# A change to a kernel

A Trainium2 kernel in raw Bass. Each change is traced through the code before it is run; then its result is given, and at the end why.

## The kernel

This version passes the check below. Parts that the changes do not touch are left out, as marked.

~~~python
from contextlib import ExitStack
import numpy as np
import concourse.bass as bass
from concourse import mybir
ACT = mybir.ActivationFunctionType
ALU = mybir.AluOpType
AX = mybir.AxisListType.X
F32 = mybir.dt.float32
F32R = mybir.dt.float32r
BF16 = mybir.dt.bfloat16
I32 = mybir.dt.int32
U32 = mybir.dt.uint32
P = 128
BATCH, SQ, SK, D = 16, 512, 1601, 256
HEADS, HD = 16, 16
GROUP = 4
NG = HEADS // GROUP
STEPS = BATCH * NG
WINDOW = 64
KC = D // P
QT = SQ // P
TOKENS = BATCH * SQ
TILES = TOKENS // P
# ... lines 24 to 27 left out
EXPERTS, TOPK, HID = 8, 2, 1024
# ... lines 29 to 41 left out
class Space:
# ... lines 43 to 45 left out
    def sb(self, name, shape, dt=F32):
        return self.ctx.enter_context(self.nc.sbuf_tensor(f"{self.stage}_{name}", shape, dt))
    def ps(self, name, shape, dt=F32):
# ... lines 49 to 53 left out
    def sems(self, name, n):
        return [self.sem(f"{name}{i}") for i in range(n)]
class Ring:
# ... lines 57 to 63 left out
    def full(self, name, n):
        return n * self.per_pass + self.names.index(name) + 1
    def before(self, name, n):
        k = self.names.index(name)
        same = [i for i in range(self.per_pass) if i % self.banks == k % self.banks]
        earlier = [i for i in same if i < k]
# ... lines 70 to 77 left out
def at_least(eng, sem, value):
    if not (isinstance(value, int) and value <= 0):
        eng.wait_ge(sem, value)
# ... lines 81 to 114 left out
def chain_link(eng, sem, base):
    count = [0]
    def link(ins):
        count[0] += 1
        ins.then_inc(sem, 1)
# ... lines 120 to 143 stand in the diff
        ones = s.sb("ones", [P, 64])
# ... lines 145 to 150 stand in the diff
        rest = [s.sb(f"rest{u}", [P, SQ]) for u in range(UNITS)]
        parts = [[s.sb(f"parts{i}{u}", [P, PART, SQ], BF16) for u in range(UNITS)] for i in range(2)]
        v0 = [s.sb(f"v0{i}", [P, QT, D]) for i in range(2)]
        xn = [s.sb(f"xn{i}", [P, QT, D]) for i in range(2)]
        xnT = [s.sb(f"xnT{i}", [P, KC, SQ]) for i in range(2)]
# ... lines 156 to 158 left out
        const_in, mask_in = s.sem("const_in"), s.sem("mask_in")
        ctx_in, x_rd = s.sems("ctx_in", BUFS), s.sems("x_in", BUFS)
        full, read = s.sem("full"), s.sem("read")
        t_full, t_read = s.sem("t_full"), s.sem("t_read")
        zero_set, half_set, ones_set, ones_out = (
            s.sem("zero_set"), s.sem("half_set"), s.sem("ones_set"), s.sem("ones_out"))
        xbuf_zeroed, dump_in, dump_set = s.sems("xbuf_zeroed", 2), s.sem("dump_in"), s.sem("dump_set")
# ... lines 166 to 187 stand in the diff
                sp.dma_start(t[:, :], d[k]).then_inc(const_in, 16)
            for h in range(2):
                sp.dma_start(bv0[:, h, :], d["bv0"].partition_broadcast(P)).then_inc(const_in, 16)
            sp.dma_start(cos[:, :], d["cos"]).then_inc(const_in, 16)
            sp.dma_start(sin[:, :], d["sin"]).then_inc(const_in, 16)
# ... lines 193 to 197 left out
            def store_parts(n, u):
                sp.wait_ge(low_done[u], n + 1)
                rows = d["k0" if u < 2 else "q0"].rearrange("(b g) r (h k) -> b g (r h) k", g=NG, h=GROUP)[n]
# ... lines 201 to 204 left out
            for n in range(BATCH):
                if n > 0:
                    store_parts(n - 1, 2)
# ... lines 208 to 214 stand in the diff
                if n == 0:
                    sp.wait_ge(rows_done, 2)
                    sp.dma_start(d["bias1"], bias[:, :]).then_inc(rows_out, 16)
# ... lines 218 to 220 left out
            for i in range(2):
                for u in range(UNITS):
# ... lines 223 to 226 left out
        def _(pool):
# ... lines 228 to 232 left out
            def power(n):
                pool.wait_ge(var_done, n + 1)
                nc.gpsimd.tensor_tensor(rstd[:, :], var_eps[:, :], minus_half[:, :], ALU.pow).then_inc(rstd_done, 1)
            def zero_rows(k):
                t, rows = zero[k % 2], slice(k * ZROWS, (k + 1) * ZROWS)
                at_least(pool, xbuf_zeroed[k % 2], 16 * (k // 2))
# ... lines 239 to 249 stand in the diff
                                        ALU.subtract).then_inc(low_done[u], 1)
            power(0)
            pool.wait_ge(ones_set, 1)
# ... lines 253 to 267 stand in the diff
                    pool.wait_ge(zero_set, 2)
# ... lines 269 to 276 stand in the diff
                pool.wait_ge(xbuf_zeroed[i], 16 * ((ZEROS + 1 - i) // 2))
# ... lines 278 to 283 stand in the diff
                    act.wait_ge(parts_out[n % 2][u], 32 * (n // 2))
                nc.scalar.copy(parts[n % 2][u][:, 0, :], whole[u][:, :]).then_inc(high_done[u], 1)
            def mid(n, u):
                act.wait_ge(rest_done[u], n + 1)
                nc.scalar.copy(parts[n % 2][u][:, 1, :], rest[u][:, :]).then_inc(mid_done[u], 1)
            def read_turned(n):
# ... lines 290 to 311 stand in the diff
        def _(dve):
            def measure(n):
                dve.wait_ge(x_rd[n % BUFS], 16 * (n // BUFS + 1))
                for i in range(QT):
                    ins = nc.vector.bn_stats(stats[:, i, :], x_in[n % BUFS][:, i, :])
                ins.then_inc(stats_done, 1)
                dve.wait_ge(stats_done, n + 1)
                for i in range(QT):
                    ins = nc.vector.bn_aggr(mv[:, i, :], stats[:, i, :])
                ins.then_inc(mean_done, 1)
                dve.wait_ge(mean_done, n + 1)
                nc.vector.tensor_scalar(var_eps[:, :], mv[:, :, 1], EPS, None, ALU.add).then_inc(var_done, 1)
            def centre(n):
# ... lines 325 to 327 left out
                for i in range(QT):
                    ins = nc.vector.tensor_scalar(xn[n % 2][:, i, :], x_in[n % BUFS][:, i, :], mv[:, i, 0:1],
                                                  rstd[:, i:i + 1], ALU.subtract, ALU.mult)
                ins.then_inc(xn_done, 1)
            def rest_of(n, u):
                dve.wait_ge(high_done[u], n + 1)
                if n > 0:
# ... lines 335 to 356 stand in the diff
                                            ALU.add).then_inc(read, 1)
            for n in range(2):
                measure(n)
# ... lines 360 to 390 stand in the diff
                for c in range(KC):
                    at_least(pe, t_read, KC * (n - 1) + c + 1)
# ... lines 393 to 427 stand in the diff
        self.n = i * 4 + k
        self.slot, self.par = k % 4, k % 2
        self.turn = i + k // 4
# ... lines 431 to 440 left out
class Eighth:
    def __init__(self, i, k):
        self.i, self.k = i, k
        self.n = i * 8 + k
        self.slot, self.par, self.group = k % 8, k % 2, k % GROUP
        self.turn, self.batch = i + k // 8, i * 2 + k // GROUP
# ... lines 447 to 451 left out
def window_attention(nc, d):
# ... lines 453 to 455 left out
    HQ = GROUP * QT
# ... lines 457 to 459 left out
    UNITS = GROUP
# ... lines 461 to 485 left out
    with ExitStack() as ctx:
        sp_ = Space(nc, ctx, "win")
        sb, ps = sp_.sb, sp_.ps
# ... lines 489 to 505 left out
        sem, sems = sp_.sem, sp_.sems
        const_in, ones_in, pads_set, zeros_set = sem("const_in"), sem("ones_in"), sem("pads_set"), sem("zeros_set")
        stack_in, shift_in = sems("stack_in", STACKS), sems("shift_in", STACKS)
# ... lines 509 to 514 left out
        attn_out = sems("attn_out", 2)
# ... lines 516 to 520 left out
        def _(sp):
# ... lines 522 to 525 left out
            def load(s):
# ... lines 527 to 529 left out
                for parts in (3, 2, 1):
                    rows = parts * HD
                    sp.dma_start(k[at:at + rows, :, :], src[0:rows].rearrange("r (h k) -> r h k", h=GROUP)).then_inc(into, 16)
                    at += rows
                at = 0
                for part, times in ((0, 3), (1, 2), (2, 1)):
                    for _ in range(times):
                        sp.dma_start(q[at:at + HD, :, :].rearrange("r h k -> r (h k)"),
                                     srq[part * HD:(part + 1) * HD]).then_inc(into, 16)
# ... lines 539 to 546 left out
            def window(s, first, left):
                if not first:
                    sp.wait_ge(score_full, UNITS * s.n)
                    sp.sem_inc(carry, 1)
# ... lines 551 to 562 left out
        def _(pool):
            for i in range(2):
                nc.gpsimd.memset(vaug[i][:, :, :, :], 0.0).then_inc(pads_set, 1)
                pool.wait_ge(pads_set, 2 * i + 1)
                nc.gpsimd.memset(vaug[i][:, :, :, HD:HD + 1], 1.0).then_inc(pads_set, 1)
            pool.wait_ge(pads_set, 4)
            def place_values(s):
                pool.wait_ge(value_in, 16 * (s.batch + 1))
                pool.sem_inc(place_start, 1)
# ... lines 572 to 581 left out
        def _(act):
# ... lines 583 to 596 left out
            def window(s, first, left):
                for h in range(GROUP):
                    act.wait_ge(score_full, UNITS * s.n + h + 1)
# ... lines 600 to 609 left out
        def _(dve):
# ... lines 611 to 613 left out
            def item(kind, s, j, number, bank):
                dve.wait_ge(item_full, number + 1)
                if kind == "turn":
                    if not (isinstance(s.n, int) and s.n < 2):
                        b = s.plus(-2)
                        dve.wait_ge(shift_in[b.slot], 16 * (b.turn + 1))
                    nc.vector.tensor_copy(shiftT[s.par][:, :], item_bank[bank][:, :].bitcast(BF16)[:, 0:P]).then_inc(item_read, 1)
# ... lines 621 to 646 left out
        def _(pe):
            pe.wait_ge(const_in, 32)
            def item(kind, s, j, number, bank):
                at_least(pe, item_read, number - 2)
                ps = item_bank[bank]
# ... lines 652 to 656 left out
                if j == 0:
                    pe.wait_ge(stack_in[s.slot], 16 * STACK_DMAS * (s.turn + 1))
# ... lines 659 to 666 left out
            def scores(s, h):
                at_least(pe, exp_done, UNITS * s.n + h - 1)
                ps = score[h % 2]
# ... lines 670 to 678 left out
            def values(s, kt):
                if kt == 0:
                    pe.wait_ge(vaug_done, s.n + 1)
                    at_least(pe, value_read, s.n)
                    pe.wait_ge(exp_done, UNITS * s.n + UNITS)
                for h in range(GROUP):
                    a, z = kt * P, min(kt * P + SPAN, SQ)
                    src = prob[h][s.par][:, kt // 2, kt % 2 * SPAN:kt % 2 * SPAN + z - a]
                    ins = nc.tensor.matmul(value[32 * h:32 * h + 32, a:z], vaug[s.par][:, kt, h, :], src,
                                           start=(kt == 0), stop=True, skip_group_check=True)
                if kt == kts - 1:
                    ins.then_inc(value_done, 1)
            for it in prologue:
                item(*it)
            def window(s, first, left):
                items = window_items(s, left)
                pe.wait_ge(shift_in[s.slot], 16 * (s.turn + 1))
# ... lines 696 to 707 left out
def full_attention(nc, d):
# ... lines 709 to 715 left out
    SCORE_BANKS = 4
# ... lines 717 to 721 left out
    CHUNKS = [(a, min(a + 512, SK)) for a in range(0, SK - 512, 512)] + [(SK - K_LAST - 1, SK)]
    LAST = len(CHUNKS) - 1
    VTILES = [[0, 1], [2, 3], [4, 5], [6, 7], [8, 9], [10], [11], [12]]
    KEY_JOBS = [[("K", c, j) for j in range(4)] for c in range(KC)]
    VALUE_JOBS = [("V", tiles, None) for tiles in VTILES]
    JOBS = [KEY_JOBS[0], VALUE_JOBS[0:4], KEY_JOBS[1], VALUE_JOBS[4:8]]
# ... lines 728 to 732 left out
    EXPS = KT * GROUP
    UNITS = EXPS + 4
# ... lines 735 to 760 left out
        for other in other_halves():
# ... lines 762 to 792 left out
    with ExitStack() as ctx:
        sp_ = Space(nc, ctx, "full")
        sb, ps = sp_.sb, sp_.ps
# ... lines 796 to 802 left out
        high = [sb(f"high{c}", [P, SK], F32R) for c in range(KC)]
# ... lines 804 to 813 left out
        ident = sb("ident", [P, P])
        sem, sems = sp_.sem, sp_.sems
        const_in, ones_in, ones_set, zeros_set = sem("const_in"), sem("ones_in"), sem("ones_set"), sem("zeros_set")
        ctx_in, keep_in, carry = sem("ctx_in"), sem("keep_in"), sem("carry")
        kept_done, high_start, high_done, low_done = sem("kept_done"), sem("high_start"), sem("high_done"), sem("low_done")
        stack_in, shift_in = sems("stack_in", 4), sems("shift_in", 4)
# ... lines 820 to 823 left out
        attn_out = sems("attn_out", 2)
        value_weights_in = sem("value_weights_in")
        CONSTS = 3
# ... lines 827 to 833 left out
        def _(sp):
# ... lines 835 to 839 left out
            sp.dma_start(bk[:, :], d["bk1"]).then_inc(const_in, 16)
            sp.dma_start(ident[:, :], d["ident"]).then_inc(const_in, 16)
# ... lines 842 to 851 left out
            sp.sem_inc(carry, 1)
            load_context(1, 1)
            sp.wait_ge(ones_in, 256)
            def load(s):
                k, q, into = kst[s.slot], qst[s.slot], stack_in[s.slot]
                c = s.slot // 2
                for half_row in range(2):
# ... lines 859 to 863 left out
                    sp.dma_start(k[m + BIAS_ROW:m + BIAS_ROW + 1, :, :],
                                 d["bias1"][s.turn].unsqueeze(0).unsqueeze(0).broadcast_to([1, 2, SK])).then_inc(into, 16)
# ... lines 866 to 931 left out
        def _(act):
            act.wait_ge(const_in, 16 * CONSTS)
            act.wait_ge(ones_set, 2)
            def read_job(number, at, what, b, vpar):
                kind, a, j = what
                act.wait_ge(score_full, number + 1)
                bank = score[number % SCORE_BANKS if isinstance(number, int) else at]
                if kind == "K":
# ... lines 940 to 943 left out
                    nc.scalar.activation(low[a][:, lo:hi], bank[:, 0:hi - lo], ACT.Identity,
                                         bias=bk[:, a:a + 1]).then_inc(score_read, 1)
# ... lines 946 to 1005 left out
        def _(pe):
# ... lines 1007 to 1010 left out
            def job(number, at, what, b, cpar):
                kind, a, j = what
                at_least(pe, score_read, number - SCORE_BANKS + 1)
                bank = score[number % SCORE_BANKS if isinstance(number, int) else at]
                if kind == "K":
                    if a == 0 and j == 0:
                        pe.wait_ge(ctx_in, 16 * (b + 1))
                    lo, hi = KEY_CHUNKS[j]
                    for kc in range(KC):
                        ins = nc.tensor.matmul(bank[:, 0:hi - lo], wk[:, kc, a * P:(a + 1) * P], ctxT[cpar][:, kc, lo:hi],
                                               start=(kc == 0), stop=(kc == KC - 1))
                    ins.then_inc(score_full, 1)
                else:
                    rows = min(P, SK - a[0] * P)
                    for i, t in enumerate(a):
                        for kc in range(KC):
                            ins = nc.tensor.matmul(bank[0:rows, i * D:(i + 1) * D], ctxT[cpar][:, kc, t * P:t * P + rows],
                                                   wv[:, kc, :], start=(kc == 0), stop=(kc == KC - 1))
                    ins.then_inc(score_full, 1)
            def item(kind, s, j, number, bank):
                at_least(pe, item_read, number - 2)
                ps = item_bank[bank]
# ... lines 1033 to 1054 left out
            def values(s, kt):
                rows = min(P, SK - kt * P)
                if kt == 0:
                    at_least(pe, value_read, s.n)
                pe.wait_ge(score_read, unit(s, "exp", GROUP * kt + GROUP - 1) + 1)
                for h in range(GROUP):
                    ins = nc.tensor.matmul(value[32 * h:32 * h + VW, :], vaug[batch_par(s)][0:rows, kt, GROUP * s.slot + h, :],
                                           prob_of(s, h, kt)[0:rows, :], start=(kt == 0), stop=(kt == KT - 1))
                ins.then_inc(value_done, 1)
# ... lines 1064 to 1096 left out
        ins = nc.vector.bn_stats(stats[:, i, :], x[:, i, :])
# ... lines 1098 to 1101 left out
        ins = nc.vector.bn_aggr(mv[:, i, :], stats[:, i, :])
# ... lines 1103 to 1107 left out
        ins = nc.vector.tensor_scalar(xn[:, i, :], x[:, i, :], mv[:, i, 0:1], rstd[:, i:i + 1],
                                      ALU.subtract, ALU.mult)
# ... lines 1110 to 1114 left out
def close_window(nc, d):
    GATES = [(g, m) for m in range(KC) for g in "fic"]
    NGATE = len(GATES)
    EARLY = 4
    BUFS = 3
    dattn = d["attn0"].rearrange("(b g) (h r) q -> b (g h) r q", g=NG, h=GROUP)
    with ExitStack() as ctx:
# ... lines 1122 to 1136 left out
        ident = s.sb("ident", [P, P])
# ... lines 1138 to 1143 left out
        c0 = s.sb("c0", [P, KC])
# ... lines 1145 to 1160 left out
        const_in, half_set, rec_in, raw_in = s.sem("const_in"), s.sem("half_set"), s.sem("rec_in"), s.sem("raw_in")
# ... lines 1162 to 1174 left out
        CONSTS, RECS = 8, 7
# ... lines 1176 to 1292 left out
        def _(dve):
# ... lines 1294 to 1304 left out
            def add(n):
                dve.wait_ge(res_ready, n + 1)
                if n >= BUFS:
                    dve.wait_ge(x_out[n % BUFS], 16 * (n // BUFS))
                for j in range(2):
                    dve.wait_ge(o_full, 2 * n + j + 1)
                    nc.vector.tensor_tensor(x[n % BUFS][:, 2 * j:2 * j + 2, :],
                                            obank[j][:, :].rearrange("p (i f) -> p i f", i=2),
                                            res[n % BUFS][:, 2 * j:2 * j + 2, :], ALU.add).then_inc(o_read, 1)
            def measure(n):
                dve.wait_ge(o_read, 2 * n + 2)
                for i in range(QT):
                    ins = nc.vector.bn_stats(stats[:, i, :], x[n % BUFS][:, i, :])
                ins.then_inc(stats_done, 1)
                dve.wait_ge(stats_done, n + 1)
                for i in range(QT):
                    ins = nc.vector.bn_aggr(mv[:, i, :], stats[:, i, :])
                ins.then_inc(mean_done, 1)
                dve.wait_ge(mean_done, n + 1)
                nc.vector.tensor_scalar(var_eps[:, :], mv[:, :, 1], EPS, None, ALU.add).then_inc(var_done, 1)
# ... lines 1325 to 1404 left out
        def _(pe):
# ... lines 1406 to 1421 left out
            def turn(n):
                pe.wait_ge(xn_done, n + 1)
                for c in range(KC):
                    at_least(pe, z_read, 2 * (n - 1) + c + 1)
                    for i in range(QT):
                        ins = nc.tensor.transpose(tbank[c][:, i * P:(i + 1) * P], xn[n % 2][:, i, c * P:(c + 1) * P], ident[:, :])
                    ins.then_inc(t_full, 1)
# ... lines 1429 to 1444 left out
            def from_x(n, k):
                g, m = GATES[k]
                job = NGATE * n + k
# ... lines 1448 to 1489 left out
def close_attention(nc, d, stage, last):
# ... lines 1491 to 1493 left out
    BUFS = 4
    with ExitStack() as ctx:
# ... lines 1496 to 1512 left out
        ident = s.sb("ident", [P, P])
# ... lines 1514 to 1520 left out
        const_in, half_set = s.sem("const_in"), s.sem("half_set")
# ... lines 1522 to 1528 left out
        CONSTS = 8
# ... lines 1530 to 1616 left out
        def _(dve):
# ... lines 1618 to 1628 left out
            def add(n):
                dve.wait_ge(res_ready, n + 1)
                if n >= BUFS:
                    dve.wait_ge(x_out[n % BUFS], 16 * (n // BUFS))
                for j in range(2):
                    dve.wait_ge(o_full, 2 * n + j + 1)
                    nc.vector.tensor_tensor(x[n % BUFS][:, 2 * j:2 * j + 2, :], obank[j][:, :, :],
                                            res[n % BUFS][:, 2 * j:2 * j + 2, :], ALU.add).then_inc(o_read, 1)
            def measure(n):
                dve.wait_ge(o_read, 2 * n + 2)
                for i in range(QT):
                    ins = nc.vector.bn_stats(stats[:, i, :], x[n % BUFS][:, i, :])
                ins.then_inc(stats_done, 1)
                dve.wait_ge(stats_done, n + 1)
                for i in range(QT):
                    ins = nc.vector.bn_aggr(mv[:, i, :], stats[:, i, :])
                ins.then_inc(mean_done, 1)
                dve.wait_ge(mean_done, n + 1)
                nc.vector.tensor_scalar(var_eps[:, :], mv[:, :, 1], EPS, None, ALU.add).then_inc(var_done, 1)
# ... lines 1648 to 1676 left out
        def _(pe):
# ... lines 1678 to 1701 left out
            def turn(n):
                pe.wait_ge(xn_done, n + 1)
                for c in range(KC):
                    at_least(pe, t_read, 2 * (n - 1) + c + 1)
                    for i in range(QT):
                        ins = nc.tensor.transpose(tbank[c][:, i * P:(i + 1) * P], xn[n % 2][:, i, c * P:(c + 1) * P], ident[:, :])
                    ins.then_inc(t_full, 1)
            def close(n):
                pe.wait_ge(t_read, 2 * n + 2)
                for j in range(ZJOBS):
                    if last:
                        at_least(pe, z_read, n - 1)
                        bank = zbank[n % 2][:, :, :].rearrange("p i f -> p (i f)")
# ... lines 1715 to 1734 left out
def open_full(nc, d):
    BUFS = 4
    with ExitStack() as ctx:
# ... lines 1738 to 1749 left out
        ident = s.sb("ident", [P, P])
        whole = [[s.sb(f"whole{i}{c}", [P, SQ]) for c in range(KC)] for i in range(2)]
# ... lines 1752 to 1755 left out
        const_in, half_set = s.sem("const_in"), s.sem("half_set")
# ... lines 1757 to 1761 left out
        CONSTS = 4
# ... lines 1763 to 1822 left out
        def _(act):
# ... lines 1824 to 1835 left out
            def read_queries(n):
                for c in range(KC):
# ... lines 1838 to 1840 left out
                    nc.scalar.activation(whole[n % 2][c][:, :], qbank[2 * (n % 2) + c][:, :], ACT.Identity,
                                         bias=bq[:, c:c + 1]).then_inc(q_read, 1)
# ... lines 1843 to 1849 left out
        def _(dve):
            def add(n):
                dve.wait_ge(h_done, n + 1)
                dve.wait_ge(x1_in[n % BUFS], 16 * (n // BUFS + 1))
                if n >= BUFS:
                    dve.wait_ge(x2_out[n % BUFS], 16 * (n // BUFS))
                nc.vector.tensor_tensor(x2[n % BUFS][:, :, :], x1[n % BUFS][:, :, :], h[n % 2][:, :, :], ALU.add).then_inc(x2_done, 1)
            def measure(n):
                dve.wait_ge(x2_done, n + 1)
                for i in range(QT):
                    ins = nc.vector.bn_stats(stats[:, i, :], x2[n % BUFS][:, i, :])
                ins.then_inc(stats_done, 1)
                dve.wait_ge(stats_done, n + 1)
                for i in range(QT):
                    ins = nc.vector.bn_aggr(mv[:, i, :], stats[:, i, :])
                ins.then_inc(mean_done, 1)
                dve.wait_ge(mean_done, n + 1)
                nc.vector.tensor_scalar(var_eps[:, :], mv[:, :, 1], EPS, None, ALU.add).then_inc(var_done, 1)
# ... lines 1868 to 1890 left out
        def _(pe):
            pe.wait_ge(const_in, 16 * CONSTS)
# ... lines 1893 to 1907 left out
def route(nc, d):
    CHOICES = TOPK * TILES
    with ExitStack() as ctx:
        s = Space(nc, ctx, "route")
        shape = [P, TILES, EXPERTS]
        both = [P, TOPK, TILES, EXPERTS]
# ... lines 1914 to 1935 left out
        to = s.sb("to", [P, TOPK, TILES])
        to_u = s.sb("to_u", [P, TILES, TOPK], U32)
        before = s.sb("before", [P, P], BF16)
        ones16 = s.sb("ones16", [P, P], BF16)
        BUFS = 4
        xn = [[s.sb(f"xn{k}{i}", [P, QT, XROW]) for i in range(BUFS)] for k in range(TOPK)]
        tail = s.sb("tail", [P, TOPK, TILES, 2])
        const_in, step = s.sem("const_in"), s.sem("step")
# ... lines 1944 to 1946 left out
        xn_in, scattered = s.sems("xn_in", BUFS), s.sems("scattered", BUFS)
        block = ctx.enter_context(nc.Block())
        @block.sync
        def _(sp):
# ... lines 1951 to 1953 left out
            sp.dma_start(before[:, :], d["before"]).then_inc(const_in, 16)
# ... lines 1955 to 1990 left out
        def _(dve):
# ... lines 1992 to 2037 left out
            turned = "p k t -> p t k"
            link(v.tensor_copy(tail[:, :, :, 1], weight[:, :, :]))
            v.tensor_copy(to_u[:, :, :], to[:, :, :].rearrange(turned)).then_inc(routed, 1)
# ... lines 2041 to 2046 left out
def experts(nc, d):
    NC = -(-SLOT_TILES // QT)
    CHUNKS = [(-(-SLOT_TILES * c // NC), -(-SLOT_TILES * (c + 1) // NC)) for c in range(NC)]
    HC = HID // P
    NY = SLOT_TILES
    RING = 4
# ... lines 2053 to 2056 left out
    with ExitStack() as ctx:
# ... lines 2058 to 2078 left out
        ident = s.sb("ident", [P, P])
        const_in, w_in, x_in = s.sem("const_in"), s.sems("w_in", 2), s.sems("x_in", 2)
# ... lines 2081 to 2084 left out
        y_out = s.sems("y_out", 2)
# ... lines 2086 to 2090 left out
        def before(n, par, c):
# ... lines 2092 to 2115 left out
        def _(sp):
            sp.dma_start(ident[:, :], d["ident"]).then_inc(const_in, 16)
            def load_weights(n, par):
                if not (isinstance(n, int) and n == 0):
                    sp.wait_ge(w_low_done, PIECES * n)
                    sp.wait_ge(y_read, NY * n + NY)
                    sp.sem_inc(carry, 1)
# ... lines 2123 to 2126 left out
            def load_rows(n, par, c):
                pg = parity(par, c)
                tiles = CHUNKS[c][1] - CHUNKS[c][0]
                if not (isinstance(n, int) and n == 0 and c < 2):
                    sp.wait_ge(t_full, (n * NC + (c - 1)) * 2)
                    sp.wait_ge(tail_read, n * NC + (c - 1))
                    sp.sem_inc(carry, 1)
# ... lines 2134 to 2145 left out
        def _(pool):
            def read_tail(n, par, c):
                pg, tiles = parity(par, c), CHUNKS[c][1] - CHUNKS[c][0]
                at_least(pool, y_out[pg], scattered_before(n, par, c, pg))
                pool.wait_ge(x_in[pg], before(n, par, c) + 16)
                pool.sem_inc(pool_carry, 1)
                nc.gpsimd.tensor_copy(to_token[pg][:, 0:tiles], x[pg][:, 0:tiles, D])
                nc.gpsimd.tensor_copy(weight[pg][:, 0:tiles], x[pg][:, 0:tiles, D + 1]).then_inc(tail_read, 1)
            def scatter(n, par, c, i):
                pg, number = parity(par, c), NY * n + CHUNKS[c][0] + i
                pool.wait_ge(y_read, number + 2 * NY + 1)
                pool.sem_inc(pool_carry, 1)
                nc.gpsimd.tensor_scalar(y[pg][:, i, :], y[pg][:, i, :], weight[pg][:, i:i + 1], None,
                                        ALU.mult).then_inc(y_weighted, 1)
                pool.wait_ge(y_weighted, number + 1)
                pool.sem_inc(pool_carry, 1)
# ... lines 2162 to 2177 left out
        def _(act):
            act.sem_inc(h_read, 4)
            def high_hidden(n, c, k):
                cols = (CHUNKS[c][1] - CHUNKS[c][0]) * P
                act.wait_ge(h_read, (n * NC + c) * HC + k + 5)
                nc.scalar.copy(h_high[:, k, 0:cols], h[k % RING][:, 0:cols]).then_inc(h_high_done, 1)
            def one(n, par, last):
                act.wait_ge(w_in[par], 32 * (n - par) + 64)
                for c, (a, z) in enumerate(CHUNKS):
                    cols = (z - a) * P
                    for k in range(HC):
                        act.wait_ge(h_full, (n * NC + c) * HC + k + 1)
                        if not (isinstance(n, int) and n == 0 and c == 0 and k < RING):
                            act.wait_ge(h_low_done, (n * NC + c) * HC + k + 1 - RING)
                        nc.scalar.activation(h[k % RING][:, 0:cols], hbank[k % 4][:, 0:cols], ACT.Gelu,
                                             bias=b1[par][:, k:k + 1]).then_inc(h_read, 1)
# ... lines 2194 to 2198 left out
        def _(dve):
            dve.sem_inc(y_read, 2 * NY)
            def split_weights(n, par, j):
# ... lines 2202 to 2204 left out
                nc.vector.tensor_copy(high[par][high_part], raw[part]).then_inc(w_high_done, 1)
# ... lines 2206 to 2223 left out
            def read_rows(n, par, c, i):
                pg, number = parity(par, c), NY * n + CHUNKS[c][0] + i
                bank = (par + CHUNKS[c][0] + i) % 2
                dve.wait_ge(y_full, number + 1)
                nc.vector.tensor_tensor(y_part[bank][:, :], ybank[bank][:, 1, :], b2[par][:, :], ALU.add).then_inc(y_part_done, 1)
                dve.wait_ge(y_part_done, number + 1)
                nc.vector.tensor_tensor(y[pg][:, i, :], ybank[bank][:, 0, :], y_part[bank][:, :], ALU.add).then_inc(y_read, 1)
# ... lines 2231 to 2249 left out
        def _(pe):
            pe.wait_ge(const_in, 16)
            def turn(n, par, c):
                pg = parity(par, c)
                pe.wait_ge(x_in[pg], before(n, par, c) + 16)
                for kc in range(KC):
                    if not (isinstance(n, int) and n == 0 and c == 0):
                        pe.wait_ge(t_read, (n * NC + (c - 1)) * 2 + kc + 1)
                    for i in range(CHUNKS[c][1] - CHUNKS[c][0]):
                        ins = nc.tensor.transpose(tbank[kc][:, i * P:(i + 1) * P], x[pg][:, i, kc * P:(kc + 1) * P], ident[:, :])
                    ins.then_inc(t_full, 1)
            def hidden(n, par, c, k):
# ... lines 2262 to 2264 left out
                for kc in range(KC):
                    high, low = (t[par][:, kc, k * P:(k + 1) * P] for t in (w1_high, w1_low))
                    nc.tensor.matmul(out, high, x_high[pg][:, kc, 0:cols], start=(kc == 0), stop=False)
                    nc.tensor.matmul(out, high, x_low[pg][:, kc, 0:cols], start=False, stop=False)
                    ins = nc.tensor.matmul(out, low, x_high[pg][:, kc, 0:cols], start=False, stop=(kc == KC - 1))
                ins.then_inc(h_full, 1)
            def rows(n, par, c, i):
                bank = ybank[(par + CHUNKS[c][0] + i) % 2]
                pe.wait_ge(y_read, NY * n + CHUNKS[c][0] + i + 2 * NY - 1)
                for hc in range(HC):
# ... lines 2275 to 2277 left out
                    nc.tensor.matmul(bank[:, :, :], h_high[:, hc, i * P:(i + 1) * P], w2_both[par][:, hc, :, :],
                                     start=(hc == 0), stop=False, skip_group_check=True)
                    ins = nc.tensor.matmul(bank[:, 0, :], h_low[:, hc, i * P:(i + 1) * P], w2_both[par][:, hc, 0, :],
                                           start=False, stop=(hc == HC - 1), skip_group_check=True)
                ins.then_inc(y_full, 1)
            turn(0, 0, 0)
            def one(n, par, last):
                pe.wait_ge(w_high_done, PIECES * n + 4)
                pe.wait_ge(w_low_done, PIECES * n + 4)
                for c, (a, z) in enumerate(CHUNKS):
# ... lines 2288 to 2290 left out
                    if not (last and c == NC - 1):
                        turn(*following(n, par, c))
                    if c == 0:
                        pe.wait_ge(w_high_done, PIECES * n + PIECES)
                        pe.wait_ge(w_low_done, PIECES * n + PIECES)
                    for i in range(z - a):
                        rows(n, par, c, i)
# ... lines 2298 to 2304 stand in the diff
    ang = np.arange(SQ, dtype=np.float32)[:, None] * freqs[None, :]
    row = [f for _ in range(2) for f in range(HD) for _ in range(GROUP)]
    cos = np.stack([np.cos(ang[:, f % half]) for f in row]).astype(np.float32)
    sin = np.stack([np.sin(ang[:, f % half]) * (-1 if f < half else 1) for f in row]).astype(np.float32)
    r, c = np.arange(P)[:, None], np.arange(P + WINDOW)[None, :]
    bf16 = mybir.dt.np(BF16)
    near = np.where((r <= c) & (c <= r + WINDOW), 0.0, OUTSIDE)
    first = np.where(c < WINDOW, OUTSIDE, near)
    outside = np.stack([np.concatenate(x, 1) for x in ((first, near), (near, near))], 1).astype(bf16)
    before = (r < np.arange(P)[None, :]).astype(bf16)
# ... lines 2315 to 2321 stand in the diff
        "dump_rows": (TOKENS + np.arange(EXPERTS * SLOTS) % SLOTS).reshape(P, -1).astype(np.float32),
        "expert_no": np.tile(np.arange(EXPERTS, dtype=np.float32), TILES),
    }
def lay_out(i):
    t = lambda a: np.ascontiguousarray(np.asarray(a).T)
    a = {k: np.asarray(v) for k, v in i.items()}
    out = {
# ... lines 2329 to 2347 stand in the diff
    for k in ("f", "i", "c", "o"):
        out["rw" + k] = t(a["L0_ffn_w" + k])
        out["ru" + k] = t(a["L0_ffn_u" + k])
    return {**out, **shape_constants()}
SCRATCH = {
    "q1": ([BATCH, NG, 2, 64, SQ], F32),
    "k0": ([STEPS, PART * HD, GROUP * SQ], BF16), "q0": ([STEPS, PART * HD, GROUP * SQ], BF16),
# ... lines 2355 to 2369 left out
def build(nc, d):
    for name, (shape, dt) in SCRATCH.items():
        d[name] = nc.dram_tensor(f"scratch_{name}", shape, dt, kind="Internal").ap()
# ... lines 2373 to 2385 left out
~~~

## The check

Each version is built for the chip and then run in the instruction-level simulator with its race detector on. The run must end, and the outputs must be finite and agree with the reference within bounds. A version can fail by a data race, a semaphore race, a deadlock, NaN or inf, wrong values, a read of memory that it has not written, or a refusal by the build. The simulator fills memory that was never written with NaN and refuses most reads of bytes that still belong to an earlier tile.

## Change 1, to the kernel above

~~~diff
--- before.py
+++ after.py
@@ -120,24 +120,31 @@
         eng.wait_ge(sem, base + count[0])
     return link, count
 def project_context(nc, d):
-    JOBS = ["R0a", "R0b", "R1a", "R1b", "W0", "W1", "R2a", "R2b", "R3a", "R3b"]
-    NJOB = len(JOBS)
     RING = 6
     UNITS = 4
     BUFS = 4
-    def job(name, n):
-        return NJOB * n + JOBS.index(name)
+    JOBS = []
+    for n in range(BATCH):
+        JOBS += [("R", n, 0), ("R", n, 1)]
+        if n > 0:
+            JOBS += [("X", n - 1, 2), ("X", n - 1, 3)]
+        JOBS += [("W", n, 0), ("W", n, 1), ("X", n, 0), ("X", n, 1), ("R", n, 2), ("R", n, 3)]
+    JOBS += [("X", BATCH - 1, 2), ("X", BATCH - 1, 3)]
+    NUMBER = {what: k for k, what in enumerate(JOBS)}
+    def job(kind, n, u):
+        return NUMBER[kind, n, u]
     with ExitStack() as ctx:
         s = Space(nc, ctx, "ctxp")
         bank = [s.ps(f"bank{i}", [P, 512]) for i in range(RING)]
         tbank = [s.ps(f"tbank{i}", [P, 512]) for i in range(KC)]
         ctxT = [s.sb(f"ctxT{i}", [P, KC, SQ]) for i in range(BUFS)]
         x_in = [s.sb(f"x{i}", [P, QT, D]) for i in range(BUFS)]
-        w = {k: s.sb(k, [P, KC, D]) for k in ("wk0", "wk0p", "wv0", "wq0", "wq0p")}
-        b = {k: s.sb(k, [P, KC]) for k in ("bk0", "bk0p", "bq0", "bq0p")}
+        w = {k: s.sb(k, [P, KC, D]) for k in ("wk0", "wv0", "wq0")}
+        b = {k: s.sb(k, [P, KC]) for k in ("bk0", "bq0")}
         bv0 = s.sb("bv0", [P, 2, D])
         cos, sin = s.sb("cos", [P, SQ]), s.sb("sin", [P, SQ])
         ident = s.sb("ident", [P, P])
+        partner = s.sb("partner", [P, P])
         ZROWS = 8
         zero = [s.sb(f"zero{i}", [P, ZROWS, XROW]) for i in range(2)]
         dump = s.sb("dump", [P, EXPERTS * SLOTS // P])
@@ -145,6 +152,7 @@
         mask = s.sb("mask", [BATCH, SK], I32)
         bias = s.sb("bias", [BATCH, SK])
         keep = s.sb("keep", [BATCH, SK])
+        plain = [s.sb(f"plain{u}", [P, SQ]) for u in range(UNITS)]
         turned = [s.sb(f"turned{u}", [P, SQ]) for u in range(UNITS)]
         other = [s.sb(f"other{u}", [P, SQ]) for u in range(UNITS)]
         whole = [s.sb(f"whole{u}", [P, SQ]) for u in range(UNITS)]
@@ -166,22 +174,24 @@
         rows_done, rows_out = s.sem("rows_done"), s.sem("rows_out")
         whole_done, high_done, rest_done, mid_done, low_done = (
             s.sems(k, UNITS) for k in ("whole_done", "high_done", "rest_done", "mid_done", "low_done"))
+        plain_done, turned_done, other_done = (s.sems(k, UNITS) for k in ("plain_done", "turned_done", "other_done"))
         parts_out = [s.sems(f"parts_out{i}", UNITS) for i in range(2)]
         v0_out = s.sems("v0_out", 2)
-        CONSTS = 5 + 4 + 2 + 2 + 1
+        CONSTS = 3 + 2 + 2 + 2 + 2
         block = ctx.enter_context(nc.Block())
         @block.sync
         def _(sp):
             def loads(n):
                 k = n % BUFS
                 if n >= BUFS:
-                    sp.wait_ge(full, job("W1", n - BUFS) + 1)
+                    sp.wait_ge(full, job("W", n - BUFS, 1) + 1)
                     sp.wait_ge(xn_done, n - BUFS + 1)
                 sp.dma_start(x_in[k][:, :, :], d["x"][n].rearrange("(i p) f -> p i f", p=P)).then_inc(x_rd[k], 16)
                 sp.dma_start(ctxT[k][:, :, :],
                              d["ctxT"][n].rearrange("(c p) k -> p c k", p=P)[:, :, 0:SQ]).then_inc(ctx_in[k], 16)
             loads(0)
             sp.dma_start(ident[:, :], d["ident"]).then_inc(const_in, 16)
+            sp.dma_start(partner[:, :], d["partner"]).then_inc(const_in, 16)
             for k, t in w.items():
                 sp.dma_start(t[:, :, :], d[k].rearrange("(c p) n -> p c n", p=P)).then_inc(const_in, 16)
             for k, t in b.items():
@@ -208,7 +218,7 @@
                     store_parts(n - 1, 3)
                 if n + BUFS < BATCH:
                     loads(n + BUFS)
-                sp.wait_ge(read, job("W1", n) + 1)
+                sp.wait_ge(read, 2 * n + 2)
                 sp.dma_start(d["v0"][n].rearrange("(i p) f -> p i f", p=P), v0[n % 2][:, :, :]).then_inc(v0_out[n % 2], 16)
                 store_parts(n, 0)
                 store_parts(n, 1)
@@ -239,11 +249,10 @@
                 nc.gpsimd.tensor_copy(t[:, :, D], dump[:, rows]).then_inc(dump_set, 1)
                 pool.wait_ge(dump_set, k + 1)
                 pool.dma_start(d["xbuf"].rearrange("(p r) f -> p r f", p=P)[:, rows, :], t[:, :, :]).then_inc(xbuf_zeroed[k % 2], 16)
-            def add(n, u):
-                pool.wait_ge(read, job(f"R{u}b", n) + 1)
-                if n > 0:
-                    pool.wait_ge(rest_done[u], n)
-                nc.gpsimd.tensor_tensor(whole[u][:, :], turned[u][:, :], other[u][:, :], ALU.add).then_inc(whole_done[u], 1)
+            def times_cos(n, u):
+                pool.wait_ge(plain_done[u], n + 1)
+                at_least(pool, whole_done[u], n)
+                nc.gpsimd.tensor_tensor(turned[u][:, :], plain[u][:, :], cos[:, :], ALU.mult).then_inc(turned_done[u], 1)
             def low(n, u):
                 pool.wait_ge(mid_done[u], n + 1)
                 nc.gpsimd.tensor_tensor(parts[n % 2][u][:, 2, :], rest[u][:, :], parts[n % 2][u][:, 1, :],
@@ -253,15 +262,17 @@
             pool.dma_start(d["ones1"].rearrange("(p f) -> p f", p=P), ones[:, :]).then_inc(ones_out, 16)
             power(1)
             ZEROS = EXPERTS * SLOTS // P // ZROWS
+            pool.wait_ge(const_in, 16 * CONSTS)
             for n in range(BATCH):
-                add(n, 0)
+                times_cos(n, 0)
+                times_cos(n, 1)
+                if n + 2 < BATCH:
+                    power(n + 2)
                 if n > 0:
                     low(n - 1, 2)
-                add(n, 1)
-                if n > 0:
                     low(n - 1, 3)
-                if n + 2 < BATCH:
-                    power(n + 2)
+                times_cos(n, 2)
+                times_cos(n, 3)
                 low(n, 0)
                 low(n, 1)
                 if n == 0:
@@ -269,8 +280,6 @@
                     pool.wait_ge(dump_in, 16)
                 for k in range(n * ZEROS // BATCH, (n + 1) * ZEROS // BATCH):
                     zero_rows(k)
-                add(n, 2)
-                add(n, 3)
             low(BATCH - 1, 2)
             low(BATCH - 1, 3)
             for i in range(2):
@@ -278,6 +287,14 @@
             pool.wait_ge(ones_out, 16)
         @block.scalar
         def _(act):
+            def read_plain(n, u):
+                bias_of, c = "bk0" if u < 2 else "bq0", u % 2
+                j = job("R", n, u)
+                act.wait_ge(full, j + 1)
+                at_least(act, turned_done[u], n)
+                at_least(act, other_done[u], n)
+                nc.scalar.activation(plain[u][:, :], bank[j % RING][:, :], ACT.Identity,
+                                     bias=b[bias_of][:, c:c + 1]).then_inc(plain_done[u], 1)
             def high(n, u):
                 act.wait_ge(whole_done[u], n + 1)
                 if n >= 2:
@@ -290,22 +307,28 @@
                 for c in range(KC):
                     act.wait_ge(t_full, KC * n + c + 1)
                     if n >= 2:
-                        act.wait_ge(full, job("R3b", n - 2) + 1)
+                        act.wait_ge(full, job("R", n - 2, 3) + 1)
                     nc.scalar.copy(xnT[n % 2][:, c, :], tbank[c][:, :]).then_inc(t_read, 1)
             read_turned(0)
+            act.wait_ge(const_in, 16 * CONSTS)
             for n in range(BATCH):
-                high(n, 0)
+                read_plain(n, 0)
+                read_plain(n, 1)
                 if n > 0:
+                    high(n - 1, 2)
+                    high(n - 1, 3)
                     mid(n - 1, 2)
-                high(n, 1)
-                if n > 0:
                     mid(n - 1, 3)
-                mid(n, 0)
                 if n + 1 < BATCH:
                     read_turned(n + 1)
+                high(n, 0)
+                high(n, 1)
+                read_plain(n, 2)
+                read_plain(n, 3)
+                mid(n, 0)
                 mid(n, 1)
-                high(n, 2)
-                high(n, 3)
+            high(BATCH - 1, 2)
+            high(BATCH - 1, 3)
             mid(BATCH - 1, 2)
             mid(BATCH - 1, 3)
         @block.vector
@@ -335,22 +358,19 @@
                     dve.wait_ge(low_done[u], n)
                 nc.vector.tensor_tensor(rest[u][:, :], whole[u][:, :], parts[n % 2][u][:, 0, :],
                                         ALU.subtract).then_inc(rest_done[u], 1)
-            def turn(n, u):
-                kb, kp = ("bk0", "bk0p") if u < 2 else ("bq0", "bq0p")
-                c = u % 2
-                if n > 0:
-                    dve.wait_ge(whole_done[u], n)
-                for side, to, bias_of, table in (("a", turned, kb, cos), ("b", other, kp, sin)):
-                    j = job(f"R{u}{side}", n)
-                    dve.wait_ge(full, j + 1)
-                    nc.vector.scalar_tensor_tensor(
-                        out=to[u][:, :], in0=bank[j % RING][:, :], scalar=b[bias_of][:, c:c + 1],
-                        in1=table[:, :], op0=ALU.add, op1=ALU.mult).then_inc(read, 1)
+            def times_sin(n, u):
+                dve.wait_ge(plain_done[u], n + 1)
+                nc.vector.tensor_tensor(other[u][:, :], plain[u][:, :], sin[:, :], ALU.mult).then_inc(other_done[u], 1)
+            def add(n, u):
+                j = job("X", n, u)
+                dve.wait_ge(full, j + 1)
+                dve.wait_ge(turned_done[u], n + 1)
+                nc.vector.tensor_tensor(whole[u][:, :], bank[j % RING][:, :], turned[u][:, :], ALU.add).then_inc(whole_done[u], 1)
             def values(n):
                 if n >= 2:
                     dve.wait_ge(v0_out[n % 2], 16 * (n // 2))
                 for t in range(2):
-                    j = job(f"W{t}", n)
+                    j = job("W", n, t)
                     dve.wait_ge(full, j + 1)
                     nc.vector.tensor_tensor(v0[n % 2][:, 2 * t:2 * t + 2, :],
                                             bank[j % RING][:, :].rearrange("p (i f) -> p i f", i=2), bv0[:, :, :],
@@ -360,31 +380,45 @@
                 centre(n)
             dve.wait_ge(const_in, 16 * CONSTS)
             for n in range(BATCH):
-                turn(n, 0)
+                times_sin(n, 0)
+                times_sin(n, 1)
+                if n > 0:
+                    add(n - 1, 2)
+                    add(n - 1, 3)
+                if n + 2 < BATCH:
+                    measure(n + 2)
+                values(n)
                 if n > 0:
                     rest_of(n - 1, 2)
                     rest_of(n - 1, 3)
-                if n + 2 < BATCH:
-                    measure(n + 2)
-                turn(n, 1)
-                rest_of(n, 0)
-                values(n)
+                add(n, 0)
+                add(n, 1)
                 if n + 2 < BATCH:
                     centre(n + 2)
+                rest_of(n, 0)
                 rest_of(n, 1)
                 if n == 0:
                     dve.wait_ge(mask_in, 16)
                     nc.vector.tensor_scalar(bias[:, :], mask[:, :], 0.0, MASKED, ALU.is_equal, ALU.mult).then_inc(rows_done, 1)
                     nc.vector.tensor_scalar(keep[:, :], mask[:, :], 0.0, None, ALU.not_equal).then_inc(rows_done, 1)
-                turn(n, 2)
-                turn(n, 3)
+                times_sin(n, 2)
+                times_sin(n, 3)
+            add(BATCH - 1, 2)
+            add(BATCH - 1, 3)
             rest_of(BATCH - 1, 2)
             rest_of(BATCH - 1, 3)
         @block.tensor
         def _(pe):
-            def start_job(name, n):
-                j = job(name, n)
-                at_least(pe, read, j - RING + 1)
+            def start_job(kind, n, u):
+                j = job(kind, n, u)
+                if j >= RING:
+                    was, before, i = JOBS[j - RING]
+                    if was == "R":
+                        pe.wait_ge(plain_done[i], before + 1)
+                    elif was == "X":
+                        pe.wait_ge(whole_done[i], before + 1)
+                    else:
+                        pe.wait_ge(read, 2 * before + i + 1)
                 return bank[j % RING]
             def transposes(n):
                 pe.wait_ge(xn_done, n + 1)
@@ -393,35 +427,44 @@
                     for i in range(QT):
                         ins = nc.tensor.transpose(tbank[c][:, i * P:(i + 1) * P], xn[n % 2][:, i, c * P:(c + 1) * P], ident[:, :])
                     ins.then_inc(t_full, 1)
-            def turned_pair(n, u, moving):
-                for side in "ab":
-                    name = f"R{u}{side}"
-                    weights = w[("wk0" if u < 2 else "wq0") + ("p" if side == "b" else "")]
-                    ps, c = start_job(name, n), u % 2
-                    for kc in range(KC):
-                        ins = nc.tensor.matmul(ps[:, :], weights[:, kc, c * P:(c + 1) * P], moving[:, kc, :],
-                                               start=(kc == 0), stop=(kc == KC - 1))
-                    ins.then_inc(full, 1)
+            def rows_of(n, u, moving):
+                weights, c = w["wk0" if u < 2 else "wq0"], u % 2
+                ps = start_job("R", n, u)
+                for kc in range(KC):
+                    ins = nc.tensor.matmul(ps[:, :], weights[:, kc, c * P:(c + 1) * P], moving[:, kc, :],
+                                           start=(kc == 0), stop=(kc == KC - 1))
+                ins.then_inc(full, 1)
+            def partner_rows(n, u):
+                ps = start_job("X", n, u)
+                pe.wait_ge(other_done[u], n + 1)
+                nc.tensor.matmul(ps[:, :], partner[:, :], other[u][:, :], start=True, stop=True).then_inc(full, 1)
             pe.wait_ge(const_in, 16 * CONSTS)
             transposes(0)
             for n in range(BATCH):
                 context = ctxT[n % BUFS]
                 pe.wait_ge(ctx_in[n % BUFS], 16 * (n // BUFS + 1))
                 for u in (0, 1):
-                    turned_pair(n, u, context)
+                    rows_of(n, u, context)
+                if n > 0:
+                    partner_rows(n - 1, 2)
+                    partner_rows(n - 1, 3)
                 for t in range(2):
-                    ps = start_job(f"W{t}", n)
+                    ps = start_job("W", n, t)
                     for i in range(2):
                         at = (2 * t + i) * P
                         for kc in range(KC):
                             ins = nc.tensor.matmul(ps[:, i * D:(i + 1) * D], context[:, kc, at:at + P], w["wv0"][:, kc, :],
                                                    start=(kc == 0), stop=(kc == KC - 1))
                     ins.then_inc(full, 1)
+                partner_rows(n, 0)
+                partner_rows(n, 1)
                 if n + 1 < BATCH:
                     transposes(n + 1)
                 pe.wait_ge(t_read, KC * n + KC)
                 for u in (2, 3):
-                    turned_pair(n, u, xnT[n % 2])
+                    rows_of(n, u, xnT[n % 2])
+            partner_rows(BATCH - 1, 2)
+            partner_rows(BATCH - 1, 3)
 class Step:
     def __init__(self, i, k):
         self.i, self.k = i, k
@@ -2298,7 +2341,7 @@
             expert_passes(pe, one)
 ORDER = [16 * (4 * g + h) + f for g in range(NG) for f in range(HD) for h in range(GROUP)]
 ORDER1 = [16 * (4 * g + 2 * j + m) + f for g in range(NG) for m in range(2) for f in range(HD) for j in range(2)]
-PARTNER = [16 * (4 * g + h) + (f + 8) % HD for g in range(NG) for f in range(HD) for h in range(GROUP)]
+PARTNER = [64 * g + GROUP * ((f + 8) % HD) + h for g in range(2) for f in range(HD) for h in range(GROUP)]
 def shape_constants():
     half = HD // 2
     freqs = (np.float32(1.0) / np.float32(10000.0) ** (np.arange(half, dtype=np.float32) / np.float32(half))).astype(np.float32)
@@ -2315,7 +2358,7 @@
     spread = (8 * np.arange(KC)[None, :, None] + np.arange(P)[None, None, :] // HD == np.arange(HEADS)[:, None, None])
     return {
         "spread": spread.astype(np.float32),
-        "cos": cos, "sin": sin, "ident": np.eye(P, dtype=np.float32),
+        "cos": cos, "sin": sin[PARTNER], "partner": np.eye(P, dtype=np.float32)[PARTNER], "ident": np.eye(P, dtype=np.float32),
         "ident16": np.eye(P, dtype=bf16), "outside": outside, "before": before,
         "ones16": np.ones((P, P), bf16), "ones_rows": np.ones((PART, GROUP * SQ), bf16),
         "tails": np.stack([P * np.arange(TILES)[None, :] + np.arange(P)[:, None], np.zeros((P, TILES))], 2).astype(np.float32),
@@ -2329,19 +2372,17 @@
         "x": a["x"], "ctxT": np.ascontiguousarray(a["ctx_1024"].transpose(0, 2, 1)), "mask": a["mask_BxS2_if1"],
         "wk1": t(a["L1_xattn_W_k"][ORDER1]), "wv1": t(a["L1_xattn_W_v"]), "wq1": t(a["L1_xattn_W_q"][ORDER1]),
         "wo1": t(a["L1_xattn_W_o"]),
-        "wk0": t(a["L0_xattn_k_w"][ORDER]), "wk0p": t(a["L0_xattn_k_w"][PARTNER]),
-        "wq0": t(a["L0_xattn_q_w"][ORDER]), "wq0p": t(a["L0_xattn_q_w"][PARTNER]),
+        "wk0": t(a["L0_xattn_k_w"][ORDER]), "wq0": t(a["L0_xattn_q_w"][ORDER]),
         "wv0": t(a["L0_xattn_v_w"]), "wo0": t(a["L0_xattn_o_w"]),
         "bk1": a["L1_xattn_b_k"][ORDER1], "bq1": a["L1_xattn_b_q"][ORDER1], "bv1": a["L1_xattn_b_v"], "bo1": a["L1_xattn_b_o"],
-        "bk0": a["L0_xattn_k_b"][ORDER], "bk0p": a["L0_xattn_k_b"][PARTNER],
-        "bq0": a["L0_xattn_q_b"][ORDER], "bq0p": a["L0_xattn_q_b"][PARTNER],
+        "bk0": a["L0_xattn_k_b"][ORDER], "bq0": a["L0_xattn_q_b"][ORDER],
         "bv0": a["L0_xattn_v_b"], "bo0": a["L0_xattn_o_b"],
         "wg": t(a["L1_ffn_Wg"]), "w1": a["L1_ffn_W1"], "b1": a["L1_ffn_b1"], "w2": a["L1_ffn_W2"], "b2": a["L1_ffn_b2"],
         "c0": a["L0_ffn_in_c"],
     }
     for k in ("f", "i", "c"):
         out["rb" + k] = a["L0_ffn_b" + k]
-    for k in ("bk1", "bq1", "bv1", "bk0", "bk0p", "bq0", "bq0p", "rbf", "rbi", "rbc", "c0"):
+    for k in ("bk1", "bq1", "bv1", "bk0", "bq0", "rbf", "rbi", "rbc", "c0"):
         out[k] = t(out[k].reshape(KC, P))
     out["b1"] = np.ascontiguousarray(out["b1"].reshape(EXPERTS, HID // P, P).transpose(0, 2, 1))
     out["rbo"] = a["L0_ffn_bo"]
~~~

### Trace

1. The hunks, in order.
 - `JOBS` becomes a flat list of `(kind, n, u)`, numbered by `NUMBER`.
 - `wk0p`, `wq0p`, `bk0p`, `bq0p` go. `partner` [128,128] and `plain[0..3]` [128,512] come.
 - `plain_done`, `turned_done`, `other_done` are added, 4 each; `CONSTS` changes.
 - SP: the guard in `loads` is renumbered, `partner` is loaded, and the v0 store waits on `read` at 2n+2.
 - Pool: `times_cos` replaces `add`; a `const_in` wait is added; the loop is reordered.
 - ACT: `read_plain` is added, with a `const_in` wait and a reordered loop.
 - DVE: `times_sin` and a new `add` replace `turn`; the loop is reordered.
 - PE: `start_job` waits per kind of job; `rows_of` and `partner_rows` replace `turned_pair`.
 - Host: `PARTNER`, `sin`, `partner` and the laid-out names change.

2. Constants. DMAs on `const_in`: ident 1, partner 1, w 3, b 2, bv0 2, cos 1, sin 1, so 11. `CONSTS = 3 + 2 + 2 + 2 + 2` is 11. Pool waits for it before reading `cos`, ACT before the biases, DVE before `sin`, PE before `partner`. Every new constant is written before it is read.

3. Space. Removed: two 2048-byte weights and two 8-byte biases. Added: 512 bytes and 4 × 2048. Net growth is 4592 bytes per partition. The large buffers (ctxT 16K, x 16K, w 6K, five sets of four at 8K, parts 24K, v0/xn/xnT 24K, mask group about 19K, zero about 16K, tables) come to about 170K, well under the roughly 208K usable. PSUM stays at 6 + 2 = 8 banks.

4. Does the PE order equal `JOBS`? n=0: R0 R1 W0 W1 X0 X1 R2 R3, numbers 0 to 7. PE issues rows_of 0,1; W; partner_rows 0,1; transposes; rows_of 2,3. n=1: R(1,0)=8, R(1,1)=9, X(0,2)=10, X(0,3)=11, W=12,13, X=14,15, R=16,17; the PE code agrees. The tail X(15,2), X(15,3) are 158 and 159. `full` therefore reaches j+1 exactly when job j ends.

5. Bank reuse. Job 6, R(0,2), takes bank 0 from R(0,0) and waits `plain_done[0] >= 1`. Job 8 waits `read >= 1` for W(0,0), job 9 `read >= 2`. Job 10, X(0,2), waits `whole_done[0] >= 1`. Job 158 follows job 152, X(15,0)=8+140+6=154 being in the same pass; 152 is W(15,0), so job 158 waits `read >= 31`, its exact count. Each job has one reader, and each wait names that reader's increment.

6. Step 5's arithmetic, recounted. Pass n≥1 starts at 8+10(n-1), so pass 15 starts at 148: R 148,149, X 150,151, W 152,153, X 154,155, R 156,157. The conclusion for 158 holds. Is any bank shared by two readers at once? Successive owners are separated by that wait, so no collision.

7. `plain[u]`. ACT writes it for n after `turned_done[u] >= n` and `other_done[u] >= n`, which cover the Pool and DVE reads of n-1. Both readers wait `plain_done[u] >= n + 1`. `turned[u]` is rewritten after `whole_done[u] >= n`, the DVE read of n-1.

8. `other[u]`: can `times_sin(n,u)` overwrite it while the matmul X(n-1,u) reads? It waits only on `plain_done`. For u=0, DVE ran `add(n-1,0)` in pass n-1, whose `dve.wait_ge(full, j + 1)` covers the matmul. For u=2, `add(n-1,2)` stands earlier in pass n than `times_sin(n,2)`. That closes it for n=1, 8 and 15 alike.

9. `whole[u]`: the old `pool.wait_ge(rest_done[u], n)` went with the old add. The new `add(n,u)` writes on DVE. ACT's `high(n-1,u)` read is covered because `rest_of(n-1,u)` waited `high_done[u]`, earlier on DVE. The DVE read in `rest_of(n-1,u)`: `add(n,u)` waits on X(n,u), which waits `other_done[u] >= n + 1`, from a `times_sin` queued after that `rest_of`. The Trainium skill calls the VectorE queue strict FIFO, so the read is finished. In the other direction, `rest_of` waits on `high_done`, which implies `whole_done`, so the same-engine read after write is closed by a semaphore.

10. `rest` and `parts`: `rest_of` keeps `low_done[u] >= n`, which follows `mid_done`. `high` keeps the `parts_out` wait, and `mid` and `low` follow it through semaphores. `xnT[n % 2]` is freed by `job("R", n - 2, 3) + 1`. `ctxT` is last read by W(n,1), as `loads` waits. `read` now gets only two increments per pass from `values`, so 2n+2 is right.

11. Deadlock, pass 0. PE R0,R1; ACT plain 0,1; DVE sin 0,1; Pool cos 0,1. DVE `measure(2)` lets Pool `power(2)` run. W feeds `values(0)`; X0,X1 feed `add(0,0)`, `add(0,1)`. PE `transposes(1)` waits `xn_done >= 2` (set before the loop) and `t_read` of pass 0; ACT `read_turned(1)` frees PE nothing it already needs. ACT high 0,1, then plain 2,3 from R2,R3. DVE `centre(2)`, `rest_of(0,0)`, `rest_of(0,1)`; ACT mid 0,1; Pool low 0,1.

12. Middle pass, n=8. DVE `add(7,2)` needs X(7,2), whose bank needs `whole_done[0] >= 8`, set in pass 7; `turned_done[2] >= 8` is from pass 7 too. ACT `mid(7,2)` needs `rest_of(7,2)`, behind `values(8)`; for its banks W(8) needs only plain of (7,2), (7,3). Pool `low(7,2)` follows `power(10)`, whose `measure(10)` precedes `values(8)`. `times_cos(8,2)` needs `read_plain(8,2)`, needing R(8,2), bank owner X(7,2), consumed. Pass 15: the tails add, high, rest, mid, low run in that order. SP's store of n-1 parts needs `low(n-1,3)`, which needs nothing from that SP pass. No cycle is visible.

13. Values. `PARTNER[64g+4f+h] = 64g+4((f+8)%16)+h`, an involution matching `row` and `ORDER` inside a 128-row chunk. `partner[k,m]=1` when m=PARTNER[k]; the matmul computes lhsT.T @ rhs, so out[m]=other[PARTNER[m]]. `other[k]=plain[k]*sin_old[PARTNER[k]]`, hence out[m]=plain[PARTNER[m]]*sin_old[m], bias included: the old product. For m=0, f=0: partner row 32, f=8, sign of `sin_old[0]`, negative, as before.

14. Legality. `times_cos` has SBUF operands only, right for GpSimd, which has no PSUM port. `add` has one PSUM input, within the one-PSUM-input limit the Trainium skill gives. ACT reads PSUM with a [P,1] bias. The matmul output is 512 fp32, one bank.

15. Left-out lines (the wait in `centre`, SP's tail stores) are untouched. The riskiest new access is `times_sin` overwriting `other[u]` under a PE read, closed by the earlier `dve.wait_ge(full, j + 1)` in `add(n-1,u)`. The forecast is a pass.

Verdict before the run: it passes the check (chance of passing: 90 in 100).

### Result

The version passed the check. It also gave the right result on a Trainium2 chip.

## Why change 1 passed

A near version failed with a data race:

~~~text
PsumBankConflict: PSUM bank conflict (core 0): DVE READ(ctxp_bank0) and the earlier Activation READ(ctxp_bank0) both use PSUM bank 0, partitions 0-31, and nothing orders them: the earlier instruction is Activation instruction #3 and engine DVE is only synchronized with Activation instructions through #0.
Prior Instruction I-796 : ACT Activation wait:S[ctxp_full]>=1 out=[dt.float32@ctxp_plain0_set:[[512, 128], [1, 512]]] in=[dt.float32@ctxp_bank0_set:[[512, 128], [1, 512]], dt.float32@ctxp_bk0_set:[[2, 128], [1, 1]], 1, 0] func=ActivationFunctionType.Identity  update:S[ctxp_plain_done0]++1
[cut]
~~~

From that version to this one (the hunks that bear on the fault; 6 others are left out):

~~~diff
--- before.py
+++ after.py
@@ -359,10 +360,6 @@
                                         ALU.subtract).then_inc(rest_done[u], 1)
             def times_sin(n, u):
-                bias_of, c = "bk0" if u < 2 else "bq0", u % 2
-                j = job("R", n, u)
-                dve.wait_ge(full, j + 1)
-                nc.vector.scalar_tensor_tensor(
-                    out=other[u][:, :], in0=bank[j % RING][:, :], scalar=b[bias_of][:, c:c + 1],
-                    in1=sin[:, :], op0=ALU.add, op1=ALU.mult).then_inc(read, 1)
+                dve.wait_ge(plain_done[u], n + 1)
+                nc.vector.tensor_tensor(other[u][:, :], plain[u][:, :], sin[:, :], ALU.mult).then_inc(other_done[u], 1)
             def add(n, u):
                 j = job("X", n, u)
~~~

The place most exposed is an R bank of the ring. `read_plain` on ACT waits `full` for its job and reads `bank[j % RING]`. In this version nobody else reads that bank: `times_sin` opens with `dve.wait_ge(plain_done[u], n + 1)` and takes `plain[u]` from SBUF, and Pool's `times_cos` does the same.

The near version's `times_sin` instead waited `dve.wait_ge(full, j + 1)` and read `in0=bank[j % RING][:, :]` with `scalar_tensor_tensor`. `full` released ACT and DVE together. The message names the result: a DVE READ and an Activation READ (I-796, waiting `ctxp_full` >= 1 and writing `ctxp_plain0`) on `ctxp_bank0`, partitions 0-31, with nothing ordering them.

The deciding rule is on the Trainium skill's PSUM page and in the message, which agree: two engines may not use one bank and quadrant at once, reads against reads included. W and X banks have only DVE as reader, and `start_job` waits for the sole reader before PE writes a bank again. The near version itself on a chip: not run; by that page it could raise `PSUM_COLLISION` and return wrong data.

The trace in hindsight. Step 5 decided it: "Each job has one reader, and each wait names that reader's increment". Step 6 asks about two readers at once but answers only for successive owners; the within-job case rests on step 5. Recounted: 11 constant DMAs; net growth 8704 - 4112 = 4592 bytes; pass 15 starts at job 148; job 158 reuses the bank of 152, W(15,0), and waits `read` >= 31; R(8,2) is 86 and follows 80, X(7,2). Step 3's size for `zero` is a guess, since `XROW` is not printed; step 15 set aside the left-out wait in `centre`. The pass settles space, deadlock and values in the simulator, and the chip run gave the right result.

To carry over. When a change splits the reading of a PSUM result between engines, check each bank for two engines released by the same semaphore, even if both only read. A second reader that takes the SBUF copy after the first reader's own semaphore avoids the conflict.
